# Fewer semaphore waits on the tensor engine in the expert phase's per-tile step

A Trainium2 kernel in raw Bass, reviewed for correctness before it was run.

## The reference

~~~python
import numpy as np
import jax
import jax.numpy as jnp
def _softmax(x, axis=-1):
    return jax.nn.softmax(x, axis=axis)
def _gelu(x):
    return jax.nn.gelu(x, approximate=True)
def _silu(x):
    return jax.nn.silu(x)
def _sigmoid(x):
    return jax.nn.sigmoid(x)
def _layernorm(x, axis=-1, eps=1e-05):
    m = jnp.mean(x, axis=axis, keepdims=True)
    v = jnp.var(x, axis=axis, keepdims=True)
    return (x - m) / jnp.sqrt(v + eps)
def _scatter_add(tgt, idx, src, axis=0):
    return tgt.at[idx].add(src)
def _segment_sum(src, seg, n):
    return jax.ops.segment_sum(src, seg, n)
kernel_name = 'mk_decoder_preln_d1_seqx_r4_4040d3'
def setup_inputs(seed: int=0):
    np.random.seed(seed)
    _w = jnp.asarray
    def _rec_inputs():
        import jax
        import jax.numpy as jnp
        _rk = jax.random.key(seed)
        x = -0.0002928 + 1 * jax.random.normal(jax.random.fold_in(_rk, 1), (16, 128, 256), jnp.float32)
        _lenS = 128 - jax.random.randint(jax.random.fold_in(_rk, 7), (16,), 0, max(1, 128 // 4) + 1, jnp.int32)
        _lenS2 = 128 - jax.random.randint(jax.random.fold_in(_rk, 8), (16,), 0, max(1, 128 // 4) + 1, jnp.int32)
        _ctx_1024P = jax.random.normal(jax.random.fold_in(_rk, 11), (16, 16, 256), jnp.float32)
        _ctx_1024c = jax.random.dirichlet(jax.random.fold_in(_rk, 511), 0.3 * jnp.ones((16,), jnp.float32), (16, 128))
        _ctx_1024t = jnp.einsum('bsk,bkd->bsd', _ctx_1024c, _ctx_1024P)
        _ctx_1024t = _ctx_1024t * jax.lax.rsqrt(jnp.mean(jnp.square(_ctx_1024t)) + 1e-12) * 0.953939
        ctx_1024 = -1.39393e-06 + 0.999914 * (_ctx_1024t + 0.3 * jax.random.normal(jax.random.fold_in(_rk, 611), (16, 128, 256), jnp.float32))
        return (x, ctx_1024)
    x, ctx_1024 = _rec_inputs()
    def _L0_attn_setup():
        import jax, jax.numpy as jnp
        import numpy as np
        def _rope_cos_sin(m, d, dtype=jnp.float32):
            i = jnp.arange(d // 2, dtype=dtype)
            theta = jnp.power(jnp.asarray(10000.0, dtype), -2.0 * (i - 1.0) / d)
            pos = jnp.arange(m, dtype=dtype)
            ang = pos[:, None] * theta[None, :]
            return (jnp.cos(ang), jnp.sin(ang))
        def _rotate(t, cos, sin):
            te = t[..., 0::2]
            to = t[..., 1::2]
            re = te * cos + to * sin
            ro = -te * sin + to * cos
            return jnp.stack((re, ro), axis=-1).reshape(t.shape)
        key = jax.random.key(seed)
        k1, k2, k3, k4 = jax.random.split(key, 4)
        b, m, d = (4, 512, 256)
        scale = 1.0 / np.sqrt(d)
        return {'x': jax.random.normal(k1, (b, m, d), dtype=jnp.float32), 'w_q': jax.random.normal(k2, (d, d), dtype=jnp.float32) * scale, 'w_k': jax.random.normal(k3, (d, d), dtype=jnp.float32) * scale, 'w_v': jax.random.normal(k4, (d, d), dtype=jnp.float32) * scale}
    _L0_attn_all = _L0_attn_setup()
    _L0_attn_in = {k: v for k, v in _L0_attn_all.items() if k in ('w_q', 'w_k', 'w_v')}
    del _L0_attn_all
    def _L0_xattn_setup():
        import jax, jax.numpy as jnp
        import numpy as np
        B, L, D_MODEL = (2, 512, 256)
        HEADS, DH, K = (8, 128, 64)
        DILATIONS = np.array([1, 1, 2, 2, 4, 4, 8, 8], dtype=np.int32)
        key = jax.random.key(seed)
        ks = jax.random.split(key, 8)
        s_in = 1.0 / np.sqrt(D_MODEL)
        s_c = 1.0 / np.sqrt(HEADS * DH)
        return {'query': jax.random.normal(ks[0], (B, L, D_MODEL), dtype=jnp.float32), 'key': jax.random.normal(ks[1], (B, L, D_MODEL), dtype=jnp.float32), 'value': jax.random.normal(ks[2], (B, L, D_MODEL), dtype=jnp.float32), 'Wq': jax.random.uniform(ks[3], (HEADS, DH, D_MODEL), minval=-s_in, maxval=s_in), 'bq': jnp.zeros((HEADS, DH), dtype=jnp.float32), 'Wk': jax.random.uniform(ks[4], (HEADS, DH, D_MODEL), minval=-s_in, maxval=s_in), 'bk': jnp.zeros((HEADS, DH), dtype=jnp.float32), 'Wv': jax.random.uniform(ks[5], (HEADS, DH, D_MODEL), minval=-s_in, maxval=s_in), 'bv': jnp.zeros((HEADS, DH), dtype=jnp.float32), 'Wc': jax.random.uniform(ks[6], (D_MODEL, HEADS * DH), minval=-s_c, maxval=s_c), 'bc': jnp.zeros((D_MODEL,), dtype=jnp.float32)}
    _L0_xattn_all = _L0_xattn_setup()
    _L0_xattn_in = {k: v for k, v in _L0_xattn_all.items() if k in ('Wq', 'bq', 'Wk', 'bk', 'Wv', 'bv', 'Wc', 'bc')}
    del _L0_xattn_all
    def _L0_ffn_setup():
        import jax, jax.numpy as jnp
        import numpy as np
        B, F, D, H, E, K = (4, 512, 256, 512, 8, 2)
        key = jax.random.key(seed)
        ks = jax.random.split(key, 9)
        sc = lambda k, shape, fan_in: jax.random.normal(k, shape, jnp.float32) * fan_in ** (-0.5)
        return {'x': jax.random.normal(ks[0], (B, F, D), jnp.float32), 'rw1': sc(ks[1], (D, D), D), 'rb1': jnp.zeros((D,), jnp.float32), 'rw2': sc(ks[2], (D, E), D), 'rb2': jnp.zeros((E,), jnp.float32), 'ew1': sc(ks[3], (E, D, H), D), 'eb1': jnp.zeros((E, H), jnp.float32), 'ew2': sc(ks[4], (E, H, D), H), 'eb2': jnp.zeros((E, D), jnp.float32)}
    _L0_ffn_all = _L0_ffn_setup()
    _L0_ffn_in = {k: v for k, v in _L0_ffn_all.items() if k in ('rw1', 'rb1', 'rw2', 'rb2', 'ew1', 'eb1', 'ew2', 'eb2')}
    del _L0_ffn_all
    return {'x': x, 'ctx_1024': ctx_1024, 'L0_attn_w_q': _L0_attn_in['w_q'], 'L0_attn_w_k': _L0_attn_in['w_k'], 'L0_attn_w_v': _L0_attn_in['w_v'], 'L0_xattn_Wq': _L0_xattn_in['Wq'], 'L0_xattn_bq': _L0_xattn_in['bq'], 'L0_xattn_Wk': _L0_xattn_in['Wk'], 'L0_xattn_bk': _L0_xattn_in['bk'], 'L0_xattn_Wv': _L0_xattn_in['Wv'], 'L0_xattn_bv': _L0_xattn_in['bv'], 'L0_xattn_Wc': _L0_xattn_in['Wc'], 'L0_xattn_bc': _L0_xattn_in['bc'], 'L0_ffn_rw1': _L0_ffn_in['rw1'], 'L0_ffn_rb1': _L0_ffn_in['rb1'], 'L0_ffn_rw2': _L0_ffn_in['rw2'], 'L0_ffn_rb2': _L0_ffn_in['rb2'], 'L0_ffn_ew1': _L0_ffn_in['ew1'], 'L0_ffn_eb1': _L0_ffn_in['eb1'], 'L0_ffn_ew2': _L0_ffn_in['ew2'], 'L0_ffn_eb2': _L0_ffn_in['eb2']}
def reference(x, ctx_1024, L0_attn_w_q, L0_attn_w_k, L0_attn_w_v, L0_xattn_Wq, L0_xattn_bq, L0_xattn_Wk, L0_xattn_bk, L0_xattn_Wv, L0_xattn_bv, L0_xattn_Wc, L0_xattn_bc, L0_ffn_rw1, L0_ffn_rb1, L0_ffn_rw2, L0_ffn_rb2, L0_ffn_ew1, L0_ffn_eb1, L0_ffn_ew2, L0_ffn_eb2):
    import jax
    import jax.numpy as jnp
    def _L0_attn_ref(x, w_q, w_k, w_v):
        import jax, jax.numpy as jnp
        import numpy as np
        def _rope_cos_sin(m, d, dtype=jnp.float32):
            i = jnp.arange(d // 2, dtype=dtype)
            theta = jnp.power(jnp.asarray(10000.0, dtype), -2.0 * (i - 1.0) / d)
            pos = jnp.arange(m, dtype=dtype)
            ang = pos[:, None] * theta[None, :]
            return (jnp.cos(ang), jnp.sin(ang))
        def _rotate(t, cos, sin):
            te = t[..., 0::2]
            to = t[..., 1::2]
            re = te * cos + to * sin
            ro = -te * sin + to * cos
            return jnp.stack((re, ro), axis=-1).reshape(t.shape)
        b, m, d = x.shape
        q = jnp.einsum('bmd,ed->bme', x, w_q)
        k = jnp.einsum('bmd,ed->bme', x, w_k)
        v = jnp.einsum('bmd,ed->bme', x, w_v)
        cos, sin = _rope_cos_sin(m, d, x.dtype)
        q_rot = _rotate(q, cos, sin)
        k_rot = _rotate(k, cos, sin)
        scores = jnp.einsum('bqd,bkd->bqk', q_rot, k_rot) / jnp.sqrt(jnp.asarray(d, x.dtype))
        causal = jnp.tril(jnp.ones((m, m), dtype=bool))
        scores = jnp.where(causal[None], scores, jnp.asarray(-jnp.inf, scores.dtype))
        attn = jax.nn.softmax(scores, axis=-1)
        return jnp.einsum('bqk,bkd->bqd', attn, v)
    def _L0_xattn_ref(query, key, value, Wq, bq, Wk, bk, Wv, bv, Wc, bc):
        import jax, jax.numpy as jnp
        import numpy as np
        B, L, D_MODEL = (2, 512, 256)
        HEADS, DH, K = (8, 128, 64)
        DILATIONS = np.array([1, 1, 2, 2, 4, 4, 8, 8], dtype=np.int32)
        Lq = query.shape[-2]
        q = jnp.einsum('bld,hed->bhle', query, Wq) + bq[:, None, :]
        k = jnp.einsum('bld,hed->bhle', key, Wk) + bk[:, None, :]
        v = jnp.einsum('bld,hed->bhle', value, Wv) + bv[:, None, :]
        offsets = jnp.arange(K) - (K - 1) // 2
        dil = jnp.asarray(DILATIONS)
        idx = jnp.arange(Lq)[None, :, None] + offsets[None, None, :] * dil[:, None, None]
        valid = (idx >= 0) & (idx < Lq)
        idxc = jnp.clip(idx, 0, Lq - 1)
        gather = jax.vmap(lambda xh, ih: xh[:, ih], in_axes=(1, 0), out_axes=1)
        k_win = gather(k, idxc)
        v_win = gather(v, idxc)
        scores = jnp.einsum('bhld,bhlkd->bhlk', q, k_win)
        scores = jnp.where(valid[None], scores, jnp.asarray(-1000000000.0, scores.dtype))
        attn = jax.nn.softmax(scores, axis=-1)
        out = jnp.einsum('bhlk,bhlkd->bhld', attn, v_win)
        out = out.transpose(0, 2, 1, 3).reshape(out.shape[0], Lq, HEADS * DH)
        return out @ Wc.T + bc
    def _L0_ffn_ref(x, rw1, rb1, rw2, rb2, ew1, eb1, ew2, eb2):
        import jax, jax.numpy as jnp
        import numpy as np
        B, F, D, H, E, K = (4, 512, 256, 512, 8, 2)
        b, f, d = x.shape
        t = x.reshape(b * f, d)
        logits = jax.nn.silu(t @ rw1 + rb1) @ rw2 + rb2
        vals, idx = jax.lax.top_k(logits, K)
        rows = jnp.arange(t.shape[0])[:, None]
        masked = jnp.full_like(logits, -jnp.inf).at[rows, idx].set(vals)
        w = jax.nn.softmax(masked, axis=1)
        eh = jax.nn.silu(jnp.einsum('td,edh->teh', t, ew1) + eb1[None])
        eo = jnp.einsum('teh,ehd->ted', eh, ew2) + eb2[None]
        y = t + jnp.einsum('te,ted->td', w, eo)
        return y.reshape(b, f, d)
    x = x + _L0_attn_ref(_layernorm(x, axis=-1), L0_attn_w_q, L0_attn_w_k, L0_attn_w_v)
    x = x + _L0_xattn_ref(_layernorm(x, axis=-1), ctx_1024, ctx_1024, L0_xattn_Wq, L0_xattn_bq, L0_xattn_Wk, L0_xattn_bk, L0_xattn_Wv, L0_xattn_bv, L0_xattn_Wc, L0_xattn_bc)
    x = x + _L0_ffn_ref(_layernorm(x, axis=-1), L0_ffn_rw1, L0_ffn_rb1, L0_ffn_rw2, L0_ffn_rb2, L0_ffn_ew1, L0_ffn_eb1, L0_ffn_ew2, L0_ffn_eb2)
    return x
_drawn_inputs = setup_inputs
def setup_inputs(seed=0):
    import zlib
    import numpy as np
    out = dict(_drawn_inputs(seed))
    spreads = {'L0_xattn_bq': (0.0, 0.1),
     'L0_xattn_bk': (0.0, 0.8),
     'L0_xattn_bv': (0.0, 0.1),
     'L0_xattn_bc': (0.0, 0.1),
     'L0_ffn_rb1': (0.0, 0.1),
     'L0_ffn_rb2': (0.0, 0.1),
     'L0_ffn_eb1': (0.0, 0.386),
     'L0_ffn_eb2': (0.0, 0.1)}
    factors = {}
    for name, (base, spread) in spreads.items():
        noise = np.random.default_rng([zlib.crc32(name.encode()), seed]).standard_normal(out[name].shape)
        drawn = base * np.exp(spread * noise) if base else spread * noise
        out[name] = jnp.asarray(drawn.astype(out[name].dtype))
    for name, factor in factors.items():
        out[name] = (out[name] * factor).astype(out[name].dtype)
    return out
~~~

## The kernel before

This version passed the check below.

Parts that the change does not touch are left out, as marked.

~~~python
from contextlib import ExitStack
import numpy as np
import concourse.bass as bass
from concourse import mybir
F32 = mybir.dt.float32
F16 = mybir.dt.float16
BF16 = mybir.dt.bfloat16
U32 = mybir.dt.uint32
ALU = mybir.AluOpType
ACT = mybir.ActivationFunctionType
AX = mybir.AxisListType.X
P = 128
B, L, D = 16, 128, 256
GB = 4
G = B // GB
TOK = GB * L
KC = D // P
H, DH = 8, 128
DILATIONS = (1, 1, 2, 2, 4, 4, 8, 8)
WIN = 64
E, HID = 8, 512
MC = HID // P
PARTS = E + E // 2
EPS = 1e-5
NEG = -1e30
UP = 256.0
DOWN = 1.0 / (UP * UP)
MID = 16.0
MID_DOWN = 1.0 / (MID * UP)
ATTN_SCALE = DOWN * DOWN / float(D) ** 0.5
ROW = 2 * D + 2 * E
# ... lines 32 to 41 left out
def attention_phase(nc, shared, dram, debug_out=None):
# ... lines 43 to 48 left out
    with ExitStack() as ctx:
        def sb(name, shape, dt=F32):
            return ctx.enter_context(nc.sbuf_tensor(name, shape, dt))
        def bank(name):
            return ctx.enter_context(nc.psum_tensor(name, [P, 512], F32))
        def sem(name):
            return ctx.enter_context(nc.semaphore(name))
# ... lines 56 to 115 left out
        TPA, TPB, PJ, SC, OV, OP = 8, 7, 18, (8, 6), 2, 6
        PROJ = 14
        HALVES = (slice(0, GB // 2), slice(GB // 2, GB))
        LAST = ((("sc", SC[0] * G - 3), ("sc", SC[1] * G - 2)), (("pj", PJ * G), ("pj", PJ * G)))
# ... lines 120 to 215 left out
        def _(pool):
# ... lines 217 to 222 left out
            def front(g, r=None):
                for i, dst in enumerate((qr, kr)):
                    pool.wait_ge(pj_free[0], PJ * g + i + 1)
                    pool.wait_ge(pj_free[1], PJ * g + i + 1)
                    if r is not None:
                        pool.wait_ge(max1, g)
                    pool.tensor_tensor(dst[:, 0, :], rope[:, 0, :], rope[:, 2, :], ALU.add)
                    pool.tensor_tensor(dst[:, 1, :], rope[:, 3, :], rope[:, 1, :], ALU.subtract)\
                        .then_inc(rope_add, 1)
                    if i == 0 and r is not None:
                        power(3, r)
                power(2, g)
# ... lines 235 to 239 left out
            def back(g, more):
                for n in range(8):
                    if n == 0 and more:
                        power(1, g + 1)
                    if n >= 2:
# ... lines 245 to 260 left out
        def _(act):
# ... lines 262 to 307 left out
            def front(g, r=None):
                if r is not None:
                    part_high(r, 1)
                for i, (bank_, full, free, use) in enumerate(((ov, ov_full, ov_free, OV * g), (op, op_full, op_free, OP * g))):
# ... lines 312 to 315 left out
                project(g, 0, range(2))
                if r is not None:
                    part_high(r, 2)
                    rows_high(r)
# ... lines 320 to 329 left out
                copy(pT1[:], tpA[:]).then_inc(tpA_free, 1)
                if r is not None:
                    act.wait_ge(sc_full[0], SC[0] * r + 7)
                    copy(rTh[:], sc0[:].bitcast(F16)).then_inc(sc_free[0], 1)
                project(g, 1, range(1))
                if r is not None:
                    part_high(r, 3)
                project(g, 1, range(1, 4))
                if r is not None:
                    act.wait_ge(rope_add, 2 * g + 2)
                    router(r, SC[0] * r + 6, SC[1] * r + 4)
# ... lines 341 to 345 left out
                high(2, g, nh[:])
                project(g, 1, range(4 if r is not None else 6, 8))
                act.wait_ge(tpA_full, TPA * g + 4)
                copy(xTh[:], tpA[:].bitcast(F16)).then_inc(tpA_free, 1)
# ... lines 350 to 359 left out
            def back(g, more):
                project(g, 2, range(5))
                for n in range(8 + 4):
                    if n >= 4:
# ... lines 364 to 368 left out
                        copy(oTh[:, (m // 2) % 2, hh:hh + 4, :].rearrange("p a b -> p (a b)"), pj[m % 2][:], MID)\
                            .then_inc(o_hi, 1)
                    if more and n == 8:
                        early(g + 1, 0)
                    if more and n == 11:
                        part_high(g, 0)
                        turned(g + 1, 0)
                    if not more and n in (4, 6):
                        up_high((4, 6).index(n))
                    if n >= 8:
# ... lines 379 to 387 left out
                    last.then_inc(sc_free[s], 1)
                    if more and n == 0:
                        early(g + 1, 1)
                if more:
# ... lines 392 to 428 left out
        def _(dve):
# ... lines 430 to 565 left out
            def front(g, r=None):
                cosb = cosT.unsqueeze(1).to_broadcast([P, GB, P])
                sinb = sinT.unsqueeze(1).to_broadcast([P, GB, P])
                for i in range(2):
                    if r is not None or i:
                        dve.wait_ge(rope_add, 2 * g + i)
                    for half in range(2):
# ... lines 573 to 596 left out
                dve.reciprocal(inv1[:], sum1[:]).then_inc(inv1_done, 1)
                if r is not None:
                    part_low(r, 1)
                    part_low(r, 2)
# ... lines 601 to 614 left out
                normed(2, g, x1)
                if r is not None:
                    router(r, SC[0] * r + 6, SC[1] * r + 4)
                low(2, g, nh[:], nl[:])
                if r is not None:
                    part_low(r, 3)
                dve.wait_ge(tpB_full, TPB * g + 3)
# ... lines 622 to 635 left out
            def back(g, more):
# ... lines 637 to 658 left out
                for n in range(8 + 5):
# ... lines 660 to 678 left out
                    if n in (2, 3, 4, 5, 6, 8):
                        sums(n - 1)
                    if more and n == 2:
                        early(g + 1, 3)
                    if 3 <= n < 10:
                        transposed(n - 2)
                    if n in (4, 5, 6, 8, 10, 11):
                        outputs_low(n - 4)
                    if not more and n in (8, 9):
                        weights_low(n - 8)
                    if more and n == 12:
                        part_low(g, 0)
                    if n in (7, 9, 11, 12):
# ... lines 692 to 696 left out
                        dve.scalar_tensor_tensor(out=x2[:, b, :], in0=op[:, 0:D], scalar=MID_DOWN, in1=x1[:, b, :],
                                                 op0=ALU.mult, op1=ALU.add).then_inc(op_free, 1)
                    if more and n == 10:
                        early(g + 1, 2)
                    if more and n in (11, 12):
                        turned(g + 1, n - 11)
                    if not more and n == 9:
                        dve.wait_ge(op_free, OP * g + 2 + 2)
                        norm(3, G - 1, x2, HALVES[0])
                    if not more and n == 10:
                        normed(3, G - 1, x2, HALVES[0])
                    if not more and n == 11:
                        rows_low_half(0)
                dve.wait_ge(op_free, OP * (g + 1))
# ... lines 711 to 739 left out
        def _(pe):
# ... lines 741 to 807 left out
            def front(g, r=None):
                pe.wait_ge(tpA_free, TPA * g + 1)
                pe.wait_ge(tpB_free, TPB * g + 1)
                for i in range(4):
                    if r is None and i == 2:
                        turn_context(0)
                    if r is not None or i >= 2:
                        pe.wait_ge(pj_free[i % 2], PJ * g + i // 2)
                    three(pj[i % 2][:], lambda c: w1h[:, c, i * P:(i + 1) * P], lambda c: w1l[:, c, i * P:(i + 1) * P],
                          lambda c: xTh[:, c, :], lambda c: xTl[:, c, :]).then_inc(pj_full[i % 2], 1)
                first = ((ov, ov_full, ov_free, OV * g), (op, op_full, op_free, OP * g))
                for i, (bank_, full, free, use) in enumerate(first):
                    if r is not None:
                        pe.wait_ge(free, use)
                    for b in (2 * i, 2 * i + 1):
# ... lines 823 to 845 left out
                project(g, 0, range(4, 8))
                if r is not None:
                    turn_rows(r, SC[0] * r + 6, SC[1] * r + 4)
                else:
# ... lines 850 to 864 left out
                project(g, 1, range(1, 4))
                if r is not None:
                    router_hidden(r, SC[0] * r + 6, SC[1] * r + 4)
                if r is None:
# ... lines 869 to 875 left out
                transposes(tpA, tpB, lambda b, c: nh[:, b, c * P:(c + 1) * P],
                           lambda b, c: nl[:, b, c * P:(c + 1) * P], tpA_full, tpB_full, ln[2]["lo"], g + 1)
                if r is not None:
                    logits(r, SC[0] * r + 6)
            def back(g, more):
# ... lines 881 to 891 left out
                for n in range(8 + 4):
# ... lines 893 to 926 left out
                    if n == 3:
                        turn_quad(1)
                    if n == 11 and more:
                        turn_tokens(g + 1)
                    if n in (6, 8, 10, 11):
# ... lines 932 to 937 left out
                        for h in range(H):
                            for k, (o, w) in enumerate(((oTh, wch), (oTl, wch), (oTh, wcl))):
                                last = pe.matmul(op[:, 0:D], o[:, b % 2, h, :], w[:, h, :],
                                                 start=(h == 0 and k == 0), stop=(h == H - 1 and k == 2))
                        last.then_inc(op_full, 1)
                if more:
# ... lines 944 to 1001 left out
SLOTS = 3
STEPS = 6
LAG = 2
TILES = (B * L * 2 + E * (P - 1)) // P
TURNS = -(-TILES // STEPS)
TRAIL = 2 * LAG + SLOTS
assert TILES % SLOTS == 0 and STEPS % SLOTS == 0
SKIP = 8192
RW = ROW // 2
CONSTS = (("before", P), ("iota_p", P), ("iota_t", TILES), ("steps", B), ("less", E * E), ("token", B), ("iota8", E),
          ("ident", P), ("octal", STEPS))
def expert_phase(nc, shared, dram, out):
# ... lines 1014 to 1019 left out
    with ExitStack() as ctx:
        def sb(name, shape, dt=F32):
            return ctx.enter_context(nc.sbuf_tensor(name, shape, dt))
        def bank(name):
            return ctx.enter_context(nc.psum_tensor(name, [P, 512], F32))
        def sem(name):
            return ctx.enter_context(nc.semaphore(name))
# ... lines 1027 to 1043 left out
        ACT_ONES = 10
        ONES = (2 * B - ACT_ONES) // 2
# ... lines 1046 to 1156 left out
            def silu(t, s, after=True):
                if after:
                    act.wait_ge(h_lo, t - SLOTS + 1)
                e = act.value_load(texp_i[0:1, bass.ds(t, 1)], min_val=0, max_val=E - 1)
                act.wait_ge(h_full, t + 1)
                for m in range(MC):
                    last = act.activation(hT[s][:, m, :], hb[s][:, m * P:(m + 1) * P], ACT.Silu,
                                          bias=b1[:, bass.ds(e * MC + m, 1)], scale=DOWN)
                last.then_inc(silu_done, 1)
                act.wait_ge(silu_done, t + 1)
                if after:
                    act.wait_ge(y_full, t - SLOTS + 1)
                act.activation(hTh[s][:], hT[s][:], ACT.Copy, scale=MID).then_inc(h_hi, 1)
            for t in range(TILES):
                silu(t, t % SLOTS, after=t >= SLOTS)
            for s in range(SLOTS):
                act.wait_ge(scattered[s], 16 * (TILES // SLOTS))
            for g in range(1, G, 2):
                act.dma_start(z[:, 1, g * GB:(g + 1) * GB], picked_t[1, g]).then_inc(z1_in[g], 16)
            for g in range(1, G, 2):
                act.wait_ge(fin_done, g + 1)
                act.dma_start(out_t[g], z[:, 0, g * GB:(g + 1) * GB]).then_inc(out_done, 16)
        @block.vector
        def _(dve):
            step = [0]
            def done(ins):
                step[0] += 1
                ins.then_inc(chain, 1)
                dve.wait_ge(chain, step[0])
            dve.sem_inc(y_free, 1)
            dve.tensor_scalar(gs[:], ge[:], 1.0, None, ALU.add)
            dve.tensor_copy(beforeh[:], before)
            dve.memset(onesh[:], 1.0)
            for k in range(2):
                ins = dve.tensor_tensor(hot[:, k], iota8.unsqueeze(1).to_broadcast([P, B, E]),
                                        eidx[:, :, k:k + 1].to_broadcast([P, B, E]), ALU.is_equal)
            done(ins)
            done(dve.tensor_tensor(both[:], hot[:, 0], hot[:, 1], ALU.add))
            dve.tensor_tensor(sign[:], eidx[:, :, 0], eidx[:, :, 1], ALU.is_lt)
            done(dve.reciprocal(g1[:], gs[:]))
            dve.tensor_scalar(sign[:], sign[:], 2.0, -1.0, ALU.mult, ALU.add)
            dve.tensor_copy(iotah[:], iota_p)
            done(dve.tensor_tensor(g2[:], ge[:], g1[:], ALU.mult))
            dve.tensor_tensor(m1[:], m1[:], g1[:].unsqueeze(2).to_broadcast([P, GB, E]), ALU.mult)
            dve.tensor_tensor(m2[:], m2[:], g2[:].unsqueeze(2).to_broadcast([P, GB, E]), ALU.mult)
            done(dve.tensor_tensor(signed[:, 0], sign[:], token, ALU.mult))
            dve.tensor_scalar(signed[:, 1], signed[:, 0], -1.0, None, ALU.mult)
            dve.tensor_tensor(row[:, :, 2 * D:ROW].bitcast(F32), m1[:], m2[:], ALU.add).then_inc(last_row, 1)
            dve.memset(texp_all[:], 0.0)
            dve.wait_ge(rank_full, 1)
            done(dve.tensor_copy(count[:], rank[:, B * E:(B + 1) * E]))
            done(dve.tensor_tensor(over[:], count[:].unsqueeze(2).to_broadcast([P, E, B]),
                                   steps.unsqueeze(1).to_broadcast([P, E, B]), ALU.is_gt))
            done(dve.tensor_reduce(ntiles[:], over[:], AX, ALU.add))
            done(dve.tensor_tensor(mixed[:], ntiles[:].unsqueeze(1).to_broadcast([P, E, E]),
                                   less.rearrange("p (a b) -> p a b", a=E), ALU.mult))
            done(dve.tensor_reduce(first[:], mixed[:], AX, ALU.add))
            done(dve.tensor_scalar(first_s[:], first[:], float(P), None, ALU.mult))
            done(dve.tensor_tensor(place[:], rank[:, 0:B * E].rearrange("p (b e) -> p b e", b=B),
                                   first_s[:].unsqueeze(1).to_broadcast([P, B, E]), ALU.add))
            done(dve.tensor_tensor(placed[:].rearrange("p k b e -> p k (b e)"),
                                   hot[:].rearrange("p k b e -> p k (b e)"),
                                   place[:].rearrange("p b e -> p (b e)").unsqueeze(1).to_broadcast([P, 2, B * E]),
                                   ALU.mult))
            done(dve.tensor_reduce(slot[:], placed[:].rearrange("p k b e -> p (k b) e"), AX, ALU.add))
            done(dve.tensor_copy(sloti[:], slot[:]))
            dve.tensor_scalar(ti[:], sloti[:], 7, None, ALU.arith_shift_right)
            done(dve.tensor_scalar(ri[:], sloti[:], P - 1, None, ALU.bitwise_and))
            dve.tensor_copy(tf[:], ti[:])
            dve.tensor_scalar(minus_r[:], ri[:, 0:ACT_ONES], -1.0, None, ALU.mult).then_inc(minus_done, 1)
            done(dve.tensor_copy(rf[:], ri[:]))
            dve.tensor_tensor(hot_t[:], iotah[:, 0:TILES].unsqueeze(1).to_broadcast([P, 2 * B, TILES]),
                              tf[:].unsqueeze(2).to_broadcast([P, 2 * B, TILES]), ALU.is_equal).then_inc(hot_t_done, 1)
            for q in range(ACT_ONES, 2 * B, ONES):
                dve.tensor_tensor(hot_r[:, q:q + ONES, :], iotah[:].unsqueeze(1).to_broadcast([P, ONES, P]),
                                  rf[:, q:q + ONES].unsqueeze(2).to_broadcast([P, ONES, P]), ALU.is_equal)\
                    .then_inc(row_ones, 1)
            dve.wait_ge(b2_hi, 1)
            dve.scalar_tensor_tensor(out=b2l[:], in0=b2f[0:E, :], scalar=UP, in1=b2[0:E, :], op0=ALU.mult,
                                     op1=ALU.subtract).then_inc(b2_lo, 1)
            dve.wait_ge(table_full, 1)
            done(dve.tensor_copy(inv[:], table[:, 0:TILES]))
            done(dve.scalar_tensor_tensor(out=mag[:], in0=inv[:], scalar=-1.0, in1=inv[:], op0=ALU.mult, op1=ALU.max))
            dve.tensor_scalar(src_row[:], mag[:], -1.0, 0.0, ALU.add, ALU.max).then_inc(idx_done, 1)
            done(dve.tensor_tensor(last_t[:], first[:], ntiles[:], ALU.add))
            done(dve.tensor_tensor(below[:], last_t[:].unsqueeze(1).to_broadcast([P, TILES, E]),
                                   iota_t.unsqueeze(2).to_broadcast([P, TILES, E]), ALU.is_le))
            done(dve.tensor_reduce(texp, below[:], AX, ALU.add))
            done(dve.tensor_scalar(texp, texp, float(E - 1), None, ALU.min))
            done(dve.tensor_copy(texp_i[:], texp))
            dve.sem_inc(texp_done, 1)
            done(dve.tensor_tensor(digits[:], texp_all[:].rearrange("p (i s) -> p i s", s=STEPS),
                                   octal.unsqueeze(1).to_broadcast([P, TURNS, STEPS]), ALU.mult))
            done(dve.tensor_reduce(packed[:], digits[:], AX, ALU.add))
            dve.tensor_copy(packed_i[:], packed[:]).then_inc(packed_done, 1)
            dve.tensor_scalar(size[:], mag[:], -1.0, None, ALU.add)
            dve.tensor_scalar(isneg[:], inv[:], 0.0, float(B * L), ALU.is_lt, ALU.mult)
            done(dve.tensor_scalar(iszero[:], inv[:], 0.0, float(SKIP), ALU.is_equal, ALU.mult))
            done(dve.tensor_tensor(dsum[:], size[:], isneg[:], ALU.add))
            dve.tensor_tensor(dst_row[:], dsum[:], iszero[:], ALU.add).then_inc(dst_done, 1)
            def hidden_low(t, k):
                s = k % SLOTS
                dve.wait_ge(h_hi, t + 1)
                dve.scalar_tensor_tensor(out=hTl[s][:], in0=hT[s][:], scalar=MID, in1=hTh[s][:], op0=ALU.mult,
                                         op1=ALU.subtract).then_inc(h_lo, 1)
            def take(t, k, after=True):
                s = k % SLOTS
                e = dve.value_load(texp_i[0:1, bass.ds(t, 1)], min_val=0, max_val=E - 1)
                dve.wait_ge(tp_full, t + 1)
                dve.tensor_copy(xt[s][:].rearrange("p a b -> p (a b)"), tp[:].bitcast(F16)[:, 0:4 * P])
                if after:
                    dve.wait_ge(y_free, t - STEPS + 2)
                dve.tensor_scalar(gate[k % STEPS][:], got[s][:].bitcast(F32)[:, bass.ds(e + D, 1)], MID_DOWN, None,
                                  ALU.mult).then_inc(tp_free, 1)
            def weigh(t, k, n, after=True):
                s = k % SLOTS
                if after:
                    dve.wait_ge(scattered[s], 16 * n)
                dve.wait_ge(y_full, t + 1)
                g = gate[k % STEPS]
                dve.tensor_scalar(ys[s][:], yb[s][:, 0:D], g[:], None, ALU.mult).then_inc(y_part, 1)
                dve.wait_ge(y_part, t + 1)
                dve.scalar_tensor_tensor(out=ys[s][:], in0=yb[s][:, D:2 * D], scalar=g[:], in1=ys[s][:],
                                         op0=ALU.mult, op1=ALU.add).then_inc(y_free, 1)
            take(0, 0, after=False)
            take(1, 1, after=False)
            done(dve.tensor_scalar(early[:], iota_t.rearrange("p (n s) -> p n s", s=SLOTS)[:, :, 0], first[:, E - 1:E], None,
                                   ALU.is_lt))
            done(dve.tensor_reduce(early_n[:], early[:], AX, ALU.add))
            dve.tensor_scalar(early_i[:], early_n[:], 16.0, 16.0, ALU.mult, ALU.max).then_inc(early_done, 1)
            for t in range(TILES + LAG):
                if t + 2 < TILES:
                    take(t + 2, t + 2, after=t + 2 >= STEPS)
                if t >= LAG:
                    weigh(t - LAG, t - LAG, (t - LAG) // SLOTS, after=t - LAG >= SLOTS)
                if t < TILES:
                    hidden_low(t, t)
            dve.wait_ge(base_in, 16)
            for g in range(G):
                b = slice(g * GB, (g + 1) * GB)
                dve.wait_ge(z0_in[g], 16)
                dve.tensor_tensor(z[:, 0, b], z[:, 0, b], base[:, b, :], ALU.add).then_inc(summed, 1)
            for g in range(G):
                b = slice(g * GB, (g + 1) * GB)
                dve.wait_ge(summed, g + 1)
                dve.wait_ge(z1_in[g], 16)
                dve.tensor_tensor(z[:, 0, b], z[:, 0, b], z[:, 1, b], ALU.add).then_inc(fin_done, 1)
        @block.tensor
        def _(pe):
            LOAD_AT = 4
            def keep_warm(count):
                for _ in range(count):
                    pe.matmul(hb[0][:], identh[:], identh[:].unsqueeze(1).to_broadcast([P, 4, P]), start=True, stop=True,
                              skip_group_check=True)
            keep_warm(6)
            pe.wait_ge(chain, 2)
            flat = both[:].rearrange("p b e -> p (b e)")
            pe.matmul(rank[:, 0:B * E], beforeh[:], flat, start=True, stop=True, skip_group_check=True)
            for b in range(B):
                n = B - b
                ins = pe.matmul(rank[:, (b + 1) * E:(B + 1) * E].rearrange("p (n e) -> p n e", n=n), onesh[:],
                                both[:, b:b + 1, :].to_broadcast([P, n, E]), start=False, stop=True,
                                skip_group_check=True)
            ins.then_inc(rank_full, 1)
            for n in range(4, 18):
                pe.wait_ge(chain, n)
                keep_warm(1)
            pe.wait_ge(hot_t_done, 1)
            keep_warm(6)
            pe.wait_ge(pay_done, 1)
            for q in range(2 * B):
                j = (q + ACT_ONES) % (2 * B)
                if j == 0:
                    pe.wait_ge(act_ones, 1)
                elif j >= ACT_ONES and (j - ACT_ONES) % ONES == 0:
                    pe.wait_ge(row_ones, (j - ACT_ONES) // ONES + 1)
                ins = pe.matmul(table[:, 0:TILES], hot_r[:, j, :], pay[:, j, :], start=(q == 0), stop=(q == 2 * B - 1))
            ins.then_inc(table_full, 1)
            keep_warm(6)
            pe.wait_ge(idx_done, 1)
            keep_warm(14)
            def turn(t, k, n):
                s = k % SLOTS
                pe.wait_ge(gathered[s], 16 * n)
                pe.wait_ge(tp_free, t)
                g = got[s][:].bitcast(F16)
                v = tp[:].bitcast(F16)
                for j in range(4):
                    ins = pe.transpose(v[:, j * P:(j + 1) * P], g[:, j * P:(j + 1) * P], identh[:])
                ins.then_inc(tp_full, 1)
            down_rows = down[:].rearrange("p e m k d -> p (e m k d)")
            up_rows = up[:].rearrange("p e m k d -> p (e m k d)")
            next_turn = ctx.enter_context(pe.register("next_turn"))
            def load(i):
                pe.reg_load(next_turn, packed_i[0:1, i:i + 1])
            def experts():
                w = pe.snap(next_turn, min_val=0, max_val=E ** STEPS - 1)
                return [(w >> (3 * k)) & (E - 1) for k in range(STEPS)]
            def step(t, k, e, before, first=False):
                s, q = k % SLOTS, (k - LAG) % SLOTS
                if e is not None:
                    pe.wait_ge(tp_free, t + 1)
                for m in range(MC):
                    j = 0
                    for c in range(KC) if e is not None else ():
                        for w, x in ((0, c), (0, KC + c), (1, c)):
                            at = e * (2 * MC * D) + ((c * HID + m * P) // D * 2 + w) * D + m * P % D
                            ins = pe.matmul(hb[s][:, m * P:(m + 1) * P], up_rows[:, bass.ds(at, P)], xt[s][:, x, :],
                                            start=(j == 0), stop=(j == 3 * KC - 1))
                            j += 1
                    if m == MC - 1 and e is not None:
                        ins.then_inc(h_full, 1)
                    if before is None:
                        continue
                    if m == 0:
                        pe.wait_ge(h_lo, t - LAG + 1)
                        if not first:
                            pe.wait_ge(y_free, t - LAG - SLOTS + 2)
                    at = before * (2 * MC * D) + m * 2 * D
                    pe.matmul(yb[q][:], hTh[q][:, m, :], down_rows[:, bass.ds(at, 2 * D)],
                              start=(m == 0), stop=False, skip_group_check=True)
                    pe.matmul(yb[q][:, 0:D], hTl[q][:, m, :], down_rows[:, bass.ds(at, D)],
                              start=False, stop=False, skip_group_check=True)
                if before is not None:
                    pe.matmul(yb[q][:, 0:D], pick[:, bass.ds(before * P, P)], b2[:], start=False, stop=True,
                              skip_group_check=True).then_inc(y_full, 1)
            turn(0, 0, 1)
            turn(1, 1, 1)
            pe.wait_ge(up_lo, 2)
            pe.wait_ge(split_in, 80)
            pe.wait_ge(packed_done, 1)
            load(0)
            before, own = None, experts()
            for t in range(TILES + LAG):
                k = t % STEPS
                if k == 0 and 0 < t < TILES:
                    before, own = own, experts()
                if t == LAG:
                    pe.wait_ge(b2_lo_in, 16)
                step(t, t, own[k] if t < TILES else None, (own[k - LAG] if k >= LAG else before[k - LAG]) if t >= LAG else None,
                     first=t - LAG < SLOTS)
                if k == LOAD_AT and t // STEPS + 1 < TURNS:
                    load(t // STEPS + 1)
                if t + 2 < TILES:
                    turn(t + 2, t + 2, (t + 2) // SLOTS + 1)
def extra_data(np, n, data):
    f = np.float32
    p = np.arange(P)
    row = lambda v: np.tile(np.asarray(v, f), (P, 1))
    up_w = n["L0_ffn_ew1"].reshape(E, KC, P, HID).transpose(2, 0, 1, 3).reshape(P, E, KC * HID)
    down_w = n["L0_ffn_ew2"].reshape(E, MC, P, D).transpose(2, 0, 1, 3).reshape(P, E, MC * D)
    data["staged"] = np.concatenate([down_w, up_w[:, 0:E // 2]], axis=1).reshape(P, PARTS, MC, D)
    data["late"] = up_w[:, E // 2:E]
    data["eb1"] = n["L0_ffn_eb1"].reshape(E, MC, P).transpose(2, 0, 1).reshape(P, E * MC)
    data["pick_expert"] = np.repeat(np.tile(16.0 * np.eye(E), (2, 1)), P, axis=1).astype(np.float16)
    data["pick_expert"] = np.concatenate([data["pick_expert"], np.zeros((P - 2 * E, E * P), np.float16)])
    data["eb2"] = np.concatenate([n["L0_ffn_eb2"], np.zeros((P - E, D), n["L0_ffn_eb2"].dtype)])
    data["disp"] = np.concatenate([
        (p[:, None] < p[None, :]).astype(f), row(p), row(np.arange(TILES)), row(P * np.arange(B)),
        row((np.arange(E)[None, :] < np.arange(E)[:, None]).reshape(-1)),
        (P * np.arange(B)[None, :] + p[:, None] + 1).astype(f), row(np.arange(E)), np.eye(P, dtype=f),
        row(float(E) ** np.arange(STEPS))], axis=1)
def build(nc, a, out):
    shared = {"rows": nc.dram_tensor("rows", [B * L, ROW // 2], U32, kind="Internal").ap(),
              "picked": nc.dram_tensor("picked", [2 * B * L, D], F32, kind="Internal").ap(),
              "base": nc.dram_tensor("resid", [B * L, D], F32, kind="Internal").ap(),
              "split": nc.dram_tensor("split", [P, PARTS, MC, 2, D], F16, kind="Internal").ap()}
    with ExitStack() as ctx:
        for name, shape, dt in (("eidx", [P, B, 2], F32),
                                ("dc", [P, sum(n for _, n in CONSTS)], F32), ("identh", [P, P], F16),
                                ("up_f", [P, E, KC * HID], F32), ("up", [P, E, MC, 2, D], F16),
                                ("down", [P, E, MC, 2, D], F16),
                                ("row", [P, GB, ROW], F16), ("ge", [P, GB], F32), ("gs", [P, GB], F32),
                                ("g1", [P, GB], F32), ("g2", [P, GB], F32), ("m1", [P, GB, E], F32),
                                ("m2", [P, GB, E], F32)):
            shared[name] = ctx.enter_context(nc.sbuf_tensor(name, shape, dt))
        for name in ("up_hi", "up_lo", "row_out", "base_out", "split_in"):
            shared[name] = ctx.enter_context(nc.semaphore(name))
        shared["up_in"] = [ctx.enter_context(nc.semaphore(f"up_in{i}")) for i in range(2)]
        at, shared["cols"] = 0, {}
        for name, n in CONSTS:
            shared["cols"][name] = shared["dc"][:, at:at + n]
            at += n
        attention_phase(nc, shared, tuple(a[k] for k in ("x", "ctx", "w1", "w2", "wc", "xbias", "bc", "rw1", "rb1", "rw2",
                                                         "rb2", "consts", "disp", "staged", "late")))
        expert_phase(nc, shared, tuple(a[k] for k in ("eb1", "eb2", "pick_expert")), out)
def shape_constants(np):
    f = np.float32
    i = np.arange(D // 2, dtype=f)
    theta = np.power(f(10000.0), (f(-2.0) * (i - f(1.0)) / f(D)).astype(f)).astype(f)
    ang = (np.arange(L, dtype=f)[:, None] * theta[None, :]).astype(f)
    q = np.arange(L)[:, None]
    k = np.arange(L)[None, :]
    masks = [np.where(k <= q, 0.0, NEG)]
    for d in (1, 2, 4, 8):
        off = k - q
        ok = (off % d == 0) & (off // d >= -((WIN - 1) // 2)) & (off // d <= WIN - 1 - (WIN - 1) // 2)
        masks.append(np.where(ok, 0.0, NEG))
    return np.concatenate([np.cos(ang).T, np.sin(ang).T] + masks, axis=1).astype(f)
def kernel(**inputs):
    import numpy as np
    import concourse.bacc as bacc
    from concourse.bass_utils import run_bass_kernel_spmd
    def chunks(a):
        return a.reshape(KC, P, -1).transpose(1, 0, 2)
    n = {k: np.asarray(v) for k, v in inputs.items()}
    wq, wk, wv = n["L0_attn_w_q"], n["L0_attn_w_k"], n["L0_attn_w_v"]
    data = {
        "x": n["x"],
        "ctx": n["ctx_1024"],
        "w1": chunks(np.concatenate([wq[0::2], wq[1::2], wk[0::2], wk[1::2], wv], axis=0).T),
        "w2": chunks(np.concatenate([n["L0_xattn_" + w].reshape(H * DH, D) for w in ("Wk", "Wv", "Wq")], axis=0).T),
        "wc": n["L0_xattn_Wc"].T.reshape(H, DH, D).transpose(1, 0, 2),
        "xbias": np.concatenate([n["L0_xattn_" + w].T for w in ("bq", "bk", "bv")], axis=1),
        "bc": n["L0_xattn_bc"],
        "rw1": chunks(n["L0_ffn_rw1"]),
        "rb1": n["L0_ffn_rb1"].reshape(KC, P).T,
        "rw2": chunks(n["L0_ffn_rw2"]),
        "rb2": n["L0_ffn_rb2"],
        "consts": shape_constants(np),
    }
    extra_data(np, n, data)
    nc = bacc.Bacc("TRN2", target_bir_lowering=False, num_devices=1)
    arrays, aps = {}, {}
    for name, a in data.items():
        arrays["in_" + name] = np.ascontiguousarray(a)
        aps[name] = nc.dram_tensor("in_" + name, a.shape, mybir.dt.from_np(a.dtype), kind="ExternalInput").ap()
    out = nc.dram_tensor("out", [B, L, D], F32, kind="ExternalOutput").ap()
    build(nc, aps, out)
    r = run_bass_kernel_spmd(nc, [arrays], core_ids=[0])
    return r.results[0]["out"]
~~~

## The change

The expert phase runs a software pipeline over 39 tiles. The tensor engine transposes a gathered tile into `tp`, the vector engine copies it into `xt[s]` and increments `tp_free`, and `step` then multiplies `xt[s]` by the expert's up-projection weights. Each `turn` already waits on `tp_free` before it reuses `tp`, so the wait at the head of `step` mostly repeats a wait the tensor engine has just passed. The change keeps that wait only for the first two tiles, to save instructions in the steady state.

~~~diff
--- before.py
+++ after.py
@@ -1353,9 +1353,9 @@
                 w = pe.snap(next_turn, min_val=0, max_val=E ** STEPS - 1)
                 return [(w >> (3 * k)) & (E - 1) for k in range(STEPS)]
             def step(t, k, e, before, first=False):
                 s, q = k % SLOTS, (k - LAG) % SLOTS
-                if e is not None:
+                if e is not None and t < 2:
                     pe.wait_ge(tp_free, t + 1)
                 for m in range(MC):
                     j = 0
                     for c in range(KC) if e is not None else ():
~~~

## The check

The check is the build for the chip, then a run in the instruction-level simulator with its race detector on. The run must end, and the outputs must be finite and agree with the reference within bounds. The ways it can end:

A. it passes
B. a data race: two accesses to the same memory (SBUF, PSUM or DRAM) that nothing orders, a PSUM bank conflict among them
C. a semaphore race: a wait that different increments can meet, or an increment or clear that is not ordered with a wait and can change what the wait sees
D. deadlock or hang: instructions wait on each other for ever, whether the build finds the cycle, the simulator stops, or the run times out
E. NaN or inf turns up in an output or on the way
F. wrong values: finite, but they differ from the reference by more than the check allows
G. a read of memory that was never written or still holds another tile's data, or an access out of bounds
H. the build refuses the kernel: no space, an operand or instruction that the hardware rules do not allow, or a check of the builder such as low-precision accumulation
I. the chip stops the program with an error

## The review, before the run

Only a wait is removed, so shapes, indices, dtypes, banks and arithmetic are unchanged. The question is whether everything `pe.wait_ge(tp_free, t + 1)` ordered is still ordered on every trip.

**What the wait protected.** `take(t)` on DVE copies `tp` into `xt[s]`, then increments `tp_free` on its gate `tensor_scalar`. Hence `tp_free >= t + 1` means `xt[t % 3]` holds tile t. In `step(t)` the PE reads `xt[s][:, x, :]` as the moving operand of 24 up-projection matmuls.

**Steady state.** `turn(u)` contains `pe.wait_ge(tp_free, u)`. Trip t-1 ends with `turn(t + 1)`, which waits for `tp_free >= t + 1`. That is exactly the removed condition, so tiles 2 to 37 stay covered. Tiles 0 and 1 keep the explicit wait, although `turn(1)` and `turn(2)` already imply it.

**The tail.** TILES = (16·128·2 + 8·127)//128 = 5112//128 = 39, so the last tile is t = 38.
- Its cover would be `turn(39)` at the end of trip 37, but `if t + 2 < TILES` is 39 < 39, false.
- The last turn is `turn(38)` in trip 36. It waits for `tp_free >= 38`, which proves only `take(37)`.
- `take(38)` itself waits for `tp_full >= 39`, which `turn(38)` produces. The write of `xt[2]` therefore comes after that turn.

**Other orderings for tile 38.**
- `step(37)` waits `h_lo >= 37 - 2 + 1 = 36`, so `hidden_low(35)` is done. DVE runs that at the end of its trip 35, and `take(38)` opens trip 36. This wait falls just short.
- `step(37)` waits `y_free >= 37 - 2 - 3 + 2 = 34`. With the initial `sem_inc`, that proves `weigh(32)`, which is earlier still.
- `step(38)` waits `h_lo >= 37`, so `hidden_low(36)` is done, and it follows `take(38)` in DVE order. But this wait stands after the m = 0 up-projection matmuls, inside `if m == 0` of the down part. The m = 1 to 3 matmuls are covered; the six m = 0 matmuls are not.
- `load` waits on nothing and does not run at t = 37 or 38 (k = 1 and 2). `experts()` at t = 36 reads only a register. `gathered` orders Pool's gather, not DVE's copy.

So DVE's write of `xt[2]` for tile 38 and the PE's first six reads of it in `step(38)` have no happens-before path. In likely timing the copy finishes during `step(37)`, so the numbers may well come out right. The engines run separate streams ordered only by semaphores (the Trainium skill, "Trainium Architecture — The Big Picture"), and a detector that follows orderings should report the pair.

**Checked and found safe.**
- `xt` write after read: `take(t)` waits for `tp_full >= t + 1`, and `turn(t)` follows `step(t - 3)` in PE order.
- `tp`: `turn` still waits for `tp_free`, and `take` for `tp_full`.
- `hb[s]` reuse: `step(t - 1)` waits `h_lo >= t - 2`, so `hidden_low(t - 3)` and the `silu` before it are done.
- `yb[q]`, `hTh` and `hTl`: their `h_lo`, `y_free` and `y_full` waits are untouched.
- Semaphores: no increment moves and nothing clears `tp_free`, so no new count ambiguity arises.
- Deadlock: removing a wait adds no cycle.
- Uninitialised reads: `xt[2]` was filled by tile 35, so an early read would see stale finite data, not NaN.
- Build: no operand changes.

The least trustworthy place is `step(38)`, m = 0. A condition that also kept the wait when `t + 1 == TILES` would close it.

Chances: A 9%, B 86%, C 1%, D 1%, E 0.5%, F 1%, G 1%, H 0.3%, I 0.2%.

Forecast: B.

## The result

The version failed with a data race.

~~~text
RaceCondition: Single-core race (core 0)
READ(xt2) without proper synchronization with prior op WRITE(xt2) which is DVE instruction #811, but this READ is only synchronized with DVE instructions through #810.
Prior Instruction I-5929 : DVE TensorCopy wait:S[tp_full]>=39 out=[dt.float16@xt2_set:[[512, 128], [1, 512]]] in=[dt.float16@rank_set:[[1024, 128], [1, 512]]] 
Current Instruction I-11974 :  PE Matmult out=[dt.float32@h2_set:[[512, 128], [1, 128]]] in=[dt.float16@xt2_set:[[512, 128], [1, 128]], dt.float16@up_set:R[PE_tmp_11972][[16384, 128], [1, 128]]] start_tensor_calc=True stop_tensor_calc=False tile_size=(128, 128) tile_position=(0, 0) 
~~~

## The repair

A later version passed the same check. Against the failing version:

~~~diff
--- before.py
+++ after.py
@@ -1348,19 +1348,19 @@
             up_rows = up[:].rearrange("p e m k d -> p (e m k d)")
             next_turn = ctx.enter_context(pe.register("next_turn"))
             def load(i):
                 pe.reg_load(next_turn, packed_i[0:1, i:i + 1])
             def experts():
                 w = pe.snap(next_turn, min_val=0, max_val=E ** STEPS - 1)
                 return [(w >> (3 * k)) & (E - 1) for k in range(STEPS)]
             def step(t, k, e, before, first=False):
                 s, q = k % SLOTS, (k - LAG) % SLOTS
-                if e is not None and t < 2:
+                if t < 1 or t == TILES - 1:
                     pe.wait_ge(tp_free, t + 1)
                 for m in range(MC):
                     j = 0
                     for c in range(KC) if e is not None else ():
                         for w, x in ((0, c), (0, KC + c), (1, c)):
                             at = e * (2 * MC * D) + ((c * HID + m * P) // D * 2 + w) * D + m * P % D
                             ins = pe.matmul(hb[s][:, m * P:(m + 1) * P], up_rows[:, bass.ds(at, P)], xt[s][:, x, :],
                                             start=(j == 0), stop=(j == 3 * KC - 1))
                             j += 1
~~~

## Why

**The fault.** The change narrowed the guard at the head of `step` to `if e is not None and t < 2:`. From tile 2 on, the PE's reads of `xt[s]` depend on another wait to place them after DVE's copy in `take`. That other wait is `pe.wait_ge(tp_free, t)` in `turn`.

**Why most tiles stay ordered.** Trip t - 1 ends with `turn(t + 1, ...)`, which waits for `tp_free >= t + 1`. That is the condition the removed wait asked for in trip t. It holds only while that turn is issued, and the call stands under `if t + 2 < TILES:`.

**Why the last tile does not.** TILES is 5112 // 128 = 39, so the last tile is t = 38.
- The turn that would cover it is `turn(39)`, at the end of trip 37, but 37 + 2 < 39 is false.
- The last turn is `turn(38)`, at the end of trip 36. It waits for `tp_free >= 38`, which `take(37)` raises.
- `take(38)` waits for `tp_full >= 39`, and `turn(38)` itself raises that count. The copy into `xt[2]` therefore comes after the last wait on `tp_free`.

**How the message arises.** The write waits on `S[tp_full]>=39`, which is t + 1 for t = 38, so it is the `tensor_copy` of `take(38)`. Its target `xt2` fits 38 % 3 = 2. The read is a matmul into `h2` with `start_tensor_calc=True`, which fits j = 0 of `step(38)`; the review's count puts it at m = 0.

Before that matmul, the PE's latest news of DVE is from `step(37)`, which waits for `h_lo >= 37 - 2 + 1 = 36`, raised by `hidden_low(35)`. DVE runs that at the end of its trip 35, and trip 36 opens with `take(38)`. The tool's "only synchronized with DVE instructions through #810", one short of write #811, agrees with this, though the tool's numbering is not explained. `step(38)`'s own wait, `h_lo >= 37`, would cover the copy, but it stands after the m = 0 up-projection matmuls.

**The repair.** The active part is `t == TILES - 1` in `if t < 1 or t == TILES - 1:`. At t = 38 the PE again waits for `tp_free >= 39` before it reads `xt[2]`. `take(38)` raises that count on the gate `tensor_scalar`, which follows the copy in DVE order. This is the same real ordering the version before the change had for this tile, so it cures the race and does not merely quiet the detector.

The other two differences do not bear on the fault:
- Dropping `e is not None` changes nothing. `e` is None only for t = 39 and 40, and the new condition is false for both.
- Going from `t < 2` to `t < 1` removes the wait at t = 1. `turn(2)` at the end of trip 0 already waits for `tp_free >= 2`.

The repaired version passes with no `tp_free` wait in `step` for tiles 1 to 37, which agrees with `turn` covering them.

**Not settled.** The run stopped at one pair, so it does not show the other five m = 0 matmuls of `step(38)`; they lack the same ordering by the code. The wait kept for t = 0 looks redundant, since `turn(1)` waits for `tp_free >= 1` before `step(0)`; dropping it is not run. The values the failing version would have produced are not shown.

## On a chip

The hazard is real on a chip, because the Trainium skill's "Trainium Architecture — The Big Picture" says the engines run in parallel and are ordered only through semaphores. If the PE got there first, the first matmuls of tile 38 could read tile 35's data in `xt[2]`, in whole or in part, and give finite wrong values in `hb[2]`. TILES is the most tiles the routing can need, so tile 38 may hold no token and whether an output changes depends on the inputs. By the code, 27 matmuls of `step(37)` stand between its `h_lo` wait and `step(38)`, while DVE goes almost straight to the copy, so harm may be rare; no timing is shown.

## The review in hindsight

The review named the fault, the buffer, the tile and the letter. The deciding step was to carry the steady-state argument into the tail: "The last turn is `turn(38)` in trip 36. It waits for `tp_free >= 38`, which proves only `take(37)`."

It then looked for any other path that might order the copy. It worked out `h_lo >= 36` as `hidden_low(35)`, with `take(38)` next in DVE order, and wrote "This wait falls just short." The tool's #810 against #811 agrees. It also saw that the `h_lo` wait inside `step(38)` comes too late for the m = 0 matmuls, and the read the tool reported fits the first of these.

Its suggested condition, `t + 1 == TILES`, is the part of the repair that works. No real flaw shows.

## What to carry to other kernels

When a wait is dropped because another wait implies it, check that the other wait is issued on every trip, above all where prefetch stops at the end of a pipelined loop. Count the first and last trips with real numbers, and look at which semaphore value the final wait proves. A later wait in the same step does not protect the reads that stand before it, and a copy that probably finishes in time is not an ordering.
